# A change to a kernel

A Trainium2 kernel in raw Bass. Each change is traced through the code before it is run; then its result is given, and at the end why.

## The inputs

The reference program's inputs, by name, type and shape:

~~~text
x: float32 [2, 512, 512]
ctx_512: float32 [2, 1024, 128]
g_xattn: float32 [1]
g_ffn: float32 [1]
L0_xattn_Wq: float32 [2048, 512]
L0_xattn_w_kc_q: float32 [16, 128, 384]
L0_xattn_w_kc_kv: float32 [16, 128, 128]
L0_xattn_W_qr: float32 [16, 384, 64]
L0_xattn_W_kr: float32 [16, 128, 64]
L0_xattn_Wo: float32 [512, 2048]
L0_ffn_w1: float32 [2048, 512]
L0_ffn_g1: float32 [512]
L0_ffn_w2: float32 [2048, 512]
L0_ffn_g2: float32 [512]
L0_ffn_w3: float32 [512, 2048]
L0_ffn_g3: float32 [2048]
~~~

## The kernel

This version passes the check below. Parts that the changes do not touch are left out, as marked.

~~~python
from contextlib import ExitStack
import numpy as np
import concourse.bass as bass
from concourse import mybir
ALU = mybir.AluOpType
ACT = mybir.ActivationFunctionType
F32 = mybir.dt.float32
F32R = mybir.dt.float32r
BF16 = mybir.dt.bfloat16
FP8 = mybir.dt.float8e4
I32 = mybir.dt.int32
AX_X = mybir.AxisListType.X
P = 128
BATCH, SEQ, DIM = 2, 512, 512
LCTX, DC = 1024, 128
HEADS, HK, DCQ, R = 16, 128, 384, 64
FF = 2048
TOK = BATCH * SEQ
TT = TOK // P
ST = SEQ // P
LT = LCTX // P
DT = DIM // P
QT = DCQ // P
PAIRS = HEADS // 2
UNITS = 2 * HEADS
NF = 512
WPARTS = 4
WHALF = FF // 2
LN_EPS = 1e-05
RMS_EPS = 1e-08
QMAX = 127.0
MAGIC = 1.5 * 2.0 ** 23
ATANH_HALF = 0.5493061443340549
SCORE_STEP = {0: 0, 1: 1, 3: 2, 4: 3}
EXP_STEP = {s + 1: t for s, t in SCORE_STEP.items()}
INV_STEP = {s + 2: t for s, t in SCORE_STEP.items()}
PV_STEP = [[(1, 6)], [(1, 7)], [], [(0, 0), (0, 1)], [(0, 2)], [(0, 3)], [(0, 4)], [(0, 5)]]
ET_RING = 4
CTX_STEP = 2
WEIGHT_STEPS = {0: (3,), 1: (4,), 3: (0, 3, 6, 7)}
SIDE_STEPS = [(0, 1, 2, 4, 5, 6, 7), (1, 2, 3, 5, 6, 7), (0, 1, 2, 4, 5, 6, 7), (2, 5)]
# ... lines 42 to 53 left out
PROLOGUE_TASKS = [("m",), ("a",), ("k", 0, 0), ("k", 0, 1), ("q", 0), ("k", 1, 0), ("k", 1, 1)]
def orders(first, last):
    seq = [t for w in range(4) for _, t in sorted(side_tasks(w, first, last).items())]
    skip = ST if first else 0
    return {t: i + skip for i, t in enumerate(seq)}
ORDER = {"first": orders(True, False), "mid": orders(False, False), "last": orders(False, True)}
SIDE_PER_PAIR = len(ORDER["mid"])
SIDE_BASE = len(PROLOGUE_TASKS) - ST
HI_KINDS = ("q", "k", "b")
HI_ORDER = {v: {t: i for i, t in enumerate([t for t in o if t[0] in HI_KINDS])} for v, o in ORDER.items()}
HI_PER_PAIR = len(HI_ORDER["mid"])
HI_BASE = sum(t[0] in HI_KINDS for t in PROLOGUE_TASKS)
def side_index(p, variant, task):
    return SIDE_PER_PAIR * p + (SIDE_BASE + ORDER[variant][task])
def hi_index(p, variant, task):
    return HI_PER_PAIR * p + (HI_BASE + HI_ORDER[variant][task])
LN_VAR_DONE = 3
ROPE_DONE = 5
def build(nc, A):
    with ExitStack() as ctx:
        def sb(name, shape, dt=F32):
            return ctx.enter_context(nc.sbuf_tensor(name, shape, dt))
        def pst(name, shape, dt=F32):
            return ctx.enter_context(nc.psum_tensor(name, shape, dt))
        def sem(name):
            return ctx.enter_context(nc.semaphore(name))
# ... lines 80 to 82 left out
        wq8 = sb("wq8", [P, 3 * WPARTS, FF], FP8)
        E = sb("E", [P, 2, ST, LCTX])
# ... lines 85 to 90 left out
        g_tanh = small[:, 59:61]
# ... lines 92 to 100 left out
        def sa(name, shape, dt=F32):
            return att.enter_context(nc.sbuf_tensor(name, shape, dt))
# ... lines 103 to 130 left out
        qn12 = sb("qn12", [P, 2, 2, DIM], BF16)
        q12T = sb("q12T", [P, 2, 2, DT, P], BF16)
        y_f = sb("y_f", [P, 2, DIM])
        yg = sb("yg", [P, 2, 2, DIM])
        junk = sb("junk", [P, FF + DIM])
        sil = sb("sil", [P, 2, NF])
        h_f = sb("h_f", [P, 2, FF])
        hg = sb("hg", [P, 2, FF])
        qn3 = sb("qn3", [P, 2, FF], BF16)
        q3T = sb("q3T", [P, 2, FF // P, P], BF16)
        identb = sb("identb", [P, P], BF16)
        fs = sb("fs", [P, 128])
        f_atanh = fs[:, 0:3]
        f_scr = fs[:, 3:21]
        f_w127 = fs[:, 21:24]
        y_ms = fs[:, 24:26]
        y_rms = fs[:, 26:28]
        y_am = fs[:, 28:32]
        y_fac = fs[:, 32:36]
        y_deq = fs[:, 36:40]
        h_ms = fs[:, 40:42]
        h_rms = fs[:, 42:44]
        h_am4 = fs[:, 44:52]
        h_am = fs[:, 52:54]
        h_fac = fs[:, 54:56]
        h_deq = fs[:, 56:58]
        magic = fs[:, 58:59]
        f_mhalf = fs[:, 59:61]
        ln2_mv = fs[:, 64:80].rearrange("p (t c) -> p t c", c=2)
        ln2_rstd = fs[:, 80:88]
        ln2_eps = fs[:, 88:96]
        g_bc = E[:, 0, :, :].rearrange("p a b -> p (a b)")
        g12 = g_bc[:, 0:2 * DIM].rearrange("p (k d) -> p k d", k=2)
        g3 = g_bc[:, 2 * DIM:2 * DIM + FF]
# ... lines 165 to 167 left out
        ps_side = pst("ps_side", [P, NF])
        ps_s4 = ps_s[:, :, :].rearrange("p a (b c) -> p (a b) c", c=NF)
# ... lines 170 to 175 left out
        ld_qw, ld_kr, ld_bw, ld_g = (sem(n) for n in ("ld_qw", "ld_kr", "ld_bw", "ld_g"))
# ... lines 177 to 182 left out
        side_done, side_hi, side_freed = sem("side_done"), sem("side_hi"), sem("side_freed")
# ... lines 184 to 188 left out
        pool_passed, pe_passed = sem("pool_passed"), sem("pe_passed")
# ... lines 190 to 196 left out
        LAST_SIDE = SIDE_PER_PAIR * 7 + SIDE_BASE + len(ORDER["last"])
        def is0(p):
            return isinstance(p, int) and p == 0
        def next_unit(p, w):
            return (p, w + 1) if w < 3 else (p + 1, 0)
        def keys_index(p, variant, w):
            nw = (w + 1) % 4
            if nw == 1:
                if is0(p):
                    return len(PROLOGUE_TASKS) - 1
                return SIDE_PER_PAIR * p + (SIDE_BASE - SIDE_PER_PAIR + ORDER["mid"][("k", 1, 1)])
            return side_index(p, variant, ("k", 3, 1) if nw == 3 else ("q", nw // 2))
        y_ready, yg_ready, yam_ready, yms_ready, yms_scaled, yrms_ready, yfac_chain, q12_ready = (
            sem(n) for n in ("y_ready", "yg_ready", "yam_ready", "yms_ready", "yms_scaled", "yrms_ready",
                             "yfac_chain", "q12_ready"))
        t12_done, q12T_ready, gate_done, up_done, sil_done, h_done, hg_done, ham_ready = (
            sem(n) for n in ("t12_done", "q12T_ready", "gate_done", "up_done", "sil_done", "h_done", "hg_done",
                             "ham_ready"))
        hms_ready, hms_scaled, hrms_ready, hfac_chain, hround_done, q3_ready, t3_done, q3T_ready = (
            sem(n) for n in ("hms_ready", "hms_scaled", "hrms_ready", "hfac_chain", "hround_done", "q3_ready",
                             "t3_done", "q3T_ready"))
        mm3_done, out_done, stored, ffn_chain, atanh_dve, atanh_act, ln2_var, ln2_done = (
            sem(n) for n in ("mm3_done", "out_done", "stored", "ffn_chain", "atanh_dve", "atanh_act", "ln2_var",
                             "ln2_done"))
        HC = FF // NF
        YCH, HCH = 4, 4
        def ffn_steps(step, loop):
            step(-1, 1, prep=True)
            step(0, 0, mm=True, prep=True)
            step(1, 1, mm=True, prep=True, quant=True)
            step(2, 0, mm=True, prep=True, quant=True, out=True)
            with loop(1, 3) as j:
                for k in (1, 2):
                    step(2 * j + k, k % 2, mm=True, prep=True, quant=True, out=True)
            step(7, 1, mm=True, quant=True, out=True)
            step(8, 0, quant=True, out=True)
            step(9, 1, out=True)
        def x_tile(t):
            return x_sb[:, bass.ds(t, 1), :].rearrange("p o d -> p (o d)")
        def ffn_sp(sp):
            sp.wait_ge(et_done, LT * (UNITS - 1))
            sp.dma_start(g12[:, 0, :], A["g1"].partition_broadcast(P)).then_inc(ld_g, 16)
            sp.dma_start(g12[:, 1, :], A["g2"].partition_broadcast(P)).then_inc(ld_g, 16)
            sp.dma_start(g3, A["g3"].partition_broadcast(P)).then_inc(ld_g, 16)
            with sp.Fori(0, TT) as t:
                sp.wait_ge(out_done, t + 1)
                sp.dma_start(out_dram[:, bass.ds(t, 1), :], x_sb[:, bass.ds(t, 1), :]).then_inc(stored, 16)
            sp.wait_ge(stored, 16 * TT)
        def ffn_pool(pool):
            pool.wait_ge(ln2_var, 1)
            nc.gpsimd.tensor_tensor(ln2_rstd, ln2_eps, minus_half, ALU.pow).then_inc(ln2_done, 1)
            def inv_root(ms, scaled_sem, ready_sem, n, out, t):
                pool.sem_inc(pool_passed, 1)
                nc.gpsimd.tensor_scalar(ms, ms, 1.0 / n, RMS_EPS, ALU.mult, ALU.add).then_inc(scaled_sem, 1)
                pool.wait_ge(scaled_sem, t + 1)
                nc.gpsimd.tensor_tensor(out, ms, minus_half[:, 0:1], ALU.pow).then_inc(ready_sem, 1)
            def step(t, k, mm=False, prep=False, quant=False, out=False):
                for c in range(HC if mm else 1):
                    if mm:
                        cols = slice(c * NF, (c + 1) * NF)
                        if c == 0:
                            pool.wait_ge(ld_g, 48)
                            if not (isinstance(t, int) and t < 2):
                                pool.wait_ge(q3_ready, t - 1)
                        pool.wait_ge(h_done, 4 * t + (c + 1))
                        nc.gpsimd.tensor_tensor(hg[:, k, cols], h_f[:, k, cols], g3[:, cols], ALU.mult).then_inc(hg_done, 1)
                    if prep and c == 0:
                        pool.wait_ge(yms_ready, t + 2)
                        inv_root(y_ms[:, 1 - k:2 - k], yms_scaled, yrms_ready, DIM, y_rms[:, 1 - k:2 - k], t + 1)
                if mm:
                    pool.wait_ge(hms_ready, t + 1)
                    inv_root(h_ms[:, k:k + 1], hms_scaled, hrms_ready, FF, h_rms[:, k:k + 1], t)
            ffn_steps(step, pool.Fori)
        def ffn_pe(pe):
            pe.wait_ge(w_taken, 48)
            t12 = ps_ctx[:, :].bitcast(BF16).rearrange("p (i c s) -> p i c s", i=2, c=DT)
            t3 = ps_et[:, :, :].rearrange("p a b -> p (a b)").bitcast(BF16).rearrange("p (a c s) -> p a c s", a=2, c=8)
            def step(t, k, mm=False, prep=False, quant=False, out=False):
                for c in range(HC if mm else 0):
                    cols = slice(c * NF, (c + 1) * NF)
                    pe.wait_ge(q12T_ready, t + 1)
                    if not (isinstance(t, int) and t == 0 and c < 2):
                        pe.wait_ge(h_done, 4 * t + (c - 1))
                    pe.sem_inc(pe_passed, 1)
                    for i, done in ((0, gate_done), (1, up_done)):
                        for d in range(DT):
                            last = nc.tensor.matmul(ps_s4[:, 2 * i + c % 2, :], q12T[:, k, i, d, :],
                                                    wq8[:, DT * i + d, cols], start=(d == 0), stop=(d == DT - 1))
                        last.then_inc(done, 1)
                if prep:
                    pe.wait_ge(q12_ready, t + 2)
                    if not (isinstance(t, int) and t < 0):
                        pe.wait_ge(q12T_ready, t + 1)
                    for i in range(2):
                        for d in range(DT):
                            last = nc.tensor.transpose(t12[:, i, d, :], qn12[:, 1 - k, i, d * P:(d + 1) * P], identb[:, :])
                    last.then_inc(t12_done, 1)
                if out:
                    pe.wait_ge(q3_ready, t - 1)
                    if not (isinstance(t, int) and t < 3):
                        pe.wait_ge(q3T_ready, 2 * t - 4)
                    for a in range(2):
                        for c in range(8):
                            last = nc.tensor.transpose(t3[:, a, c, :], qn3[:, k, (8 * a + c) * P:(8 * a + c + 1) * P], identb[:, :])
                        last.then_inc(t3_done, 1)
                    pe.wait_ge(q3T_ready, 2 * t - 2)
                    if not (isinstance(t, int) and t < 3):
                        pe.wait_ge(out_done, t - 2)
                    pe.sem_inc(pe_passed, 1)
                    for f in range(FF // P):
                        last = nc.tensor.matmul(ps_side[:, :], q3T[:, k, f, :], wq8[:, 2 * DT + f // 4, (f % 4) * NF:(f % 4 + 1) * NF],
                                                start=(f == 0), stop=(f == FF // P - 1))
                    last.then_inc(mm3_done, 1)
            ffn_steps(step, pe.Fori)
        def ffn_act(act):
            act.wait_ge(atanh_dve, 4)
            nc.scalar.activation(f_scr[:, 3:6], f_scr[:, 0:3], ACT.Ln).then_inc(atanh_act, 1)
            act.wait_ge(atanh_dve, 5)
            nc.scalar.activation(f_scr[:, 6:9], f_atanh, ACT.Tanh).then_inc(atanh_act, 1)
            t12 = ps_ctx[:, :].bitcast(BF16)
            t3 = ps_et[:, :, :].rearrange("p a b -> p (a b)").bitcast(BF16).rearrange("p (a c) -> p a c", a=2)
            def step(t, k, mm=False, prep=False, quant=False, out=False):
                def silu(c):
                    act.wait_ge(gate_done, 4 * t + (c + 1))
                    nc.scalar.activation(sil[:, c % 2, :], ps_s4[:, c % 2, :], ACT.Silu,
                                         scale=y_deq[:, 2 * k:2 * k + 1]).then_inc(sil_done, 1)
                if mm:
                    silu(0)
                if prep:
                    if not (isinstance(t, int) and t < 0):
                        act.wait_ge(yms_ready, t + 1)
                    act.wait_ge(y_ready, t + 2)
                    nc.scalar.activation(junk[:, FF:], y_f[:, 1 - k, :], ACT.Square,
                                         accum_out=y_ms[:, 1 - k:2 - k]).then_inc(yms_ready, 1)
                if mm:
                    silu(1)
                    silu(2)
                if quant:
                    act.wait_ge(hfac_chain, HCH * t)
                    nc.scalar.activation(hg[:, 1 - k, :], hg[:, 1 - k, :], ACT.Identity, bias=magic,
                                         scale=h_fac[:, 1 - k:2 - k]).then_inc(hround_done, 1)
                if mm:
                    silu(3)
                if prep:
                    act.wait_ge(t12_done, t + 2)
                    copy_act(q12T[:, 1 - k, :, :, :].rearrange("p i c s -> p (i c s)"), t12).then_inc(q12T_ready, 1)
                if out:
                    for a in range(2):
                        act.wait_ge(t3_done, 2 * t + (a - 3))
                        copy_act(q3T[:, k, 8 * a:8 * a + 8, :].rearrange("p c s -> p (c s)"), t3[:, a, :]).then_inc(q3T_ready, 1)
                if mm:
                    if not (isinstance(t, int) and t < 1):
                        act.wait_ge(hms_ready, t)
                    act.wait_ge(h_done, 4 * t + 4)
                    nc.scalar.activation(junk[:, 0:FF], h_f[:, k, :], ACT.Square, accum_out=h_ms[:, k:k + 1]).then_inc(hms_ready, 1)
            ffn_steps(step, act.Fori)
        def ffn_dve(dve):
            count = [0]
            def link(ins):
                count[0] += 1
                ins.then_inc(ffn_chain, 1)
                dve.wait_ge(ffn_chain, count[0])
            one_m, arg = f_scr[:, 9:12], f_scr[:, 0:3]
            nc.vector.tensor_copy(identb[:, :], ident[:, :])
# ... lines 361 to 365 left out
            nc.vector.tensor_scalar(f_scr[:, 15:18], w_mean, 1.0, None, ALU.add).then_inc(atanh_dve, 1)
            dve.wait_ge(atanh_dve, 3)
            nc.vector.tensor_tensor(arg, f_scr[:, 15:18], f_scr[:, 12:15], ALU.mult).then_inc(atanh_dve, 1)
            for t in range(TT):
                last = nc.vector.bn_stats(ln_st[:, t, :], x_sb[:, t, :])
# ... lines 371 to 373 left out
            link(last)
            nc.vector.tensor_scalar(ln2_eps, ln2_mv[:, :, 1], LN_EPS, None, ALU.add).then_inc(ln2_var, 1)
            dve.wait_ge(atanh_act, 1)
            nc.vector.tensor_scalar(f_atanh, f_scr[:, 3:6], 0.5, None, ALU.mult).then_inc(atanh_dve, 1)
            link(nc.vector.tensor_tensor(f_scr[:, 15:18], f_scr[:, 15:18], one_m, ALU.mult))
            link(nc.vector.reciprocal(f_scr[:, 12:15], f_scr[:, 15:18]))
            dve.wait_ge(atanh_act, 2)
            link(nc.vector.tensor_tensor(f_scr[:, 6:9], w_mean, f_scr[:, 6:9], ALU.subtract))
            link(nc.vector.tensor_tensor(f_scr[:, 6:9], f_scr[:, 6:9], f_scr[:, 12:15], ALU.mult))
            link(nc.vector.tensor_tensor(f_atanh, f_atanh, f_scr[:, 6:9], ALU.add))
            link(nc.vector.tensor_scalar(f_atanh, f_atanh, 1.0 / QMAX, None, ALU.mult))
            link(nc.vector.tensor_scalar(f_w127, f_atanh, g_tanh[:, 1:2], None, ALU.mult))
            dve.wait_ge(ln2_done, 1)
            dve.wait_ge(ld_g, 48)
            def step(t, k, mm=False, prep=False, quant=False, out=False):
                n = 1 - k
                def product(c):
                    cols = slice(c * NF, (c + 1) * NF)
                    if c == 0 and not (isinstance(t, int) and t < 2):
                        dve.wait_ge(hms_ready, t - 1)
                        dve.wait_ge(hg_done, 4 * t - 4)
                    dve.wait_ge(up_done, 4 * t + (c + 1))
                    dve.wait_ge(sil_done, 4 * t + (c + 1))
                    nc.vector.scalar_tensor_tensor(h_f[:, k, cols], ps_s4[:, 2 + c % 2, :], y_deq[:, 2 * k + 1:2 * k + 2],
                                                   sil[:, c % 2, :], ALU.mult, ALU.mult).then_inc(h_done, 1)
                def chunk_max(c):
                    dve.wait_ge(hg_done, 4 * t + (c + 1))
                    nc.vector.tensor_reduce(h_am4[:, 4 * k + c:4 * k + c + 1], hg[:, k, c * NF:(c + 1) * NF], AX_X,
                                            ALU.max, apply_absolute_value=True).then_inc(ham_ready, 1)
                def prep_norm():
                    if not (isinstance(t, int) and t < 1):
                        dve.wait_ge(yms_ready, t)
                    nc.vector.tensor_scalar(y_f[:, n, :], x_tile(t + 1), fs[:, bass.ds(2 * t + 66, 1)],
                                            fs[:, bass.ds(t + 81, 1)], ALU.subtract, ALU.mult).then_inc(y_ready, 1)
                    dve.wait_ge(y_ready, t + 2)
                    nc.vector.tensor_tensor(yg[:, n, 0, :], y_f[:, n, :], g12[:, 0, :], ALU.mult)
                    nc.vector.tensor_tensor(yg[:, n, 1, :], y_f[:, n, :], g12[:, 1, :], ALU.mult).then_inc(yg_ready, 1)
                    dve.wait_ge(yg_ready, t + 2)
                    nc.vector.tensor_reduce(y_am[:, 2 * n:2 * n + 2], yg[:, n, :, :], AX_X, ALU.max,
                                            apply_absolute_value=True).then_inc(yam_ready, 1)
                def scales(am, rms, fac, deq, weight, chain, at):
                    def chained(i, ins):
                        ins.then_inc(chain, 1)
                        dve.wait_ge(chain, at + (i + 1))
                    chained(0, nc.vector.tensor_scalar(am, am, rms, 1e-4, ALU.mult, ALU.max))
                    chained(1, nc.vector.reciprocal(fac, am))
                    nc.vector.tensor_tensor(deq, am, weight, ALU.mult)
                    chained(2, nc.vector.tensor_scalar(fac, fac, rms, QMAX, ALU.mult, ALU.mult))
                def prep_quant():
                    dve.wait_ge(yrms_ready, t + 2)
                    dve.wait_ge(yam_ready, t + 2)
                    if not (isinstance(t, int) and t < 1):
                        dve.wait_ge(h_done, 4 * t)
                    scales(y_am[:, 2 * n:2 * n + 2], y_rms[:, n:n + 1], y_fac[:, 2 * n:2 * n + 2], y_deq[:, 2 * n:2 * n + 2],
                           f_atanh[:, 0:2], yfac_chain, YCH * t + YCH)
                    for i in range(2):
                        last = nc.vector.tensor_scalar(yg[:, n, i, :], yg[:, n, i, :], y_fac[:, 2 * n + i:2 * n + i + 1], MAGIC,
                                                       ALU.mult, ALU.add)
                    last.then_inc(yfac_chain, 1)
                    dve.wait_ge(yfac_chain, YCH * t + 2 * YCH)
                    nc.vector.tensor_scalar(qn12[:, n, :, :], yg[:, n, :, :], MAGIC, QMAX, ALU.subtract, ALU.min)\
                        .then_inc(q12_ready, 1)
                if mm:
                    product(0)
                if prep:
                    prep_norm()
                if mm:
                    product(1)
                    chunk_max(0)
                if quant:
                    dve.wait_ge(hrms_ready, t)
                    dve.wait_ge(ham_ready, 4 * t)
                    if not (isinstance(t, int) and t < 3):
                        dve.wait_ge(out_done, t - 2)
                    nc.vector.tensor_reduce(h_am[:, n:n + 1], h_am4[:, 4 * n:4 * n + 4], AX_X, ALU.max).then_inc(hfac_chain, 1)
                    dve.wait_ge(hfac_chain, HCH * t - (HCH - 1))
                    scales(h_am[:, n:n + 1], h_rms[:, n:n + 1], h_fac[:, n:n + 1], h_deq[:, n:n + 1], f_w127[:, 2:3],
                           hfac_chain, HCH * t - (HCH - 1))
                if mm:
                    product(2)
                    chunk_max(1)
                if prep:
                    prep_quant()
                if mm:
                    product(3)
                    chunk_max(2)
                if quant:
                    dve.wait_ge(hround_done, t)
                    if not (isinstance(t, int) and t < 3):
                        dve.wait_ge(t3_done, 2 * t - 4)
                    nc.vector.tensor_scalar(qn3[:, n, :], hg[:, n, :], MAGIC, QMAX, ALU.subtract, ALU.min).then_inc(q3_ready, 1)
                if mm:
                    chunk_max(3)
                if out:
                    dve.wait_ge(mm3_done, t - 1)
                    x = x_tile(t - 2)
                    nc.vector.scalar_tensor_tensor(x, ps_side[:, :], h_deq[:, k:k + 1], x, ALU.mult, ALU.add).then_inc(out_done, 1)
            ffn_steps(step, dve.Fori)
        def load_qw(sp, p):
            sp.dma_start(wq_s[:, :, :], A["wq"][bass.ds(p, 1)].rearrange("o h k d -> k (o h) d")).then_inc(ld_qw, 16)
            sp.dma_start(wkcq_s[:, :, :, :], A["wkcqT"][bass.ds(p, 1)].rearrange("o q h t k -> q (o h) t k")).then_inc(ld_qw, 16)
            sp.dma_start(wqr_s[:, :, :, :], A["wqr"][bass.ds(p, 1)].rearrange("o q h t r -> q (o h) t r")).then_inc(ld_qw, 16)
        def load_kr(sp, p):
            sp.dma_start(wkr_s[:, :, :], A["wkr"][bass.ds(p, 1)].rearrange("o h d r -> d (o h) r")).then_inc(ld_kr, 16)
        def sp_pair(sp, p, variant, part):
            if variant != "last":
                sp.wait_ge(side_done, 2 if is0(p) else SIDE_PER_PAIR * p + (SIDE_BASE - SIDE_PER_PAIR + ORDER["mid"][("a",)] + 1))
                load_qw(sp, p + 1)
                sp.wait_ge(wk_ready, 2 * p + 2)
# ... lines 483 to 508 left out
        def pool_unit(pool, p, w):
            for t in range(ST):
                e = E[:, w % 2, t, :]
                k = (w % 2) * ST + t
                pool.wait_ge(inv_done, 16 * p + (4 * w + t + 1))
                pool.sem_inc(pool_passed, 1)
                nc.gpsimd.tensor_scalar(e, e, rowinv[:, k:k + 1], 1.0, ALU.mult, ALU.mult).then_inc(scaled, 1)
        def pool_pair(pool, p, last=False):
            for w in range(4 - last):
                pool_unit(pool, *next_unit(p, w))
# ... lines 519 to 534 left out
        def side_matmuls(pe, p, variant, task, at=None):
# ... lines 536 to 674 left out
        def copy_act(out, in_):
            return nc.scalar.activation(out, in_, ACT.Copy)
        def side_high(act, p, variant, task, at=None):
# ... lines 678 to 690 left out
        def wk_high(act, h, ready):
            act.wait_ge(ld_kr, ready)
            copy_act(wk_hi[:, h, :, :], wkr_s[:, h, :].rearrange("p (o r) -> p o r", o=1).broadcast_to([P, 2, R]))\
                .then_inc(wkhi_ready, 1)
        def exp_tile(act, p, w, t):
            act.wait_ge(max_done, 16 * p + (4 * w + t + 1))
            k = (w % 2) * ST + t
            nc.scalar.activation(E[:, w % 2, t, :], ps_s[:, t % 2, :], ACT.Exp, bias=negmax[:, k:k + 1],
                                 accum_out=rowsum[:, k:k + 1]).then_inc(exp_done, 1)
        def ctx_high(act, p, w):
            act.wait_ge(pv_done, 32 * p + (8 * w + 8))
            copy_act(ctx_hi[:, w % 2, :], ps_ctx[:, :]).then_inc(ctxhi_done, 1)
        def sum_half(act, p, g, part):
            j, half = divmod(g, 2)
            if not (is0(p) and g == 0):
                act.wait_ge(w_taken, 6 * p + g)
            act.wait_ge(ld_w[half], 48 * p + 16 * (j + 1))
            at = part * 2 + (8 * j + half)
            nc.scalar.activation(w_neg[:, :], w_stage[:, half, :], ACT.Abs, accum_out=w_sum[:, bass.ds(at, 1)])\
                .then_inc(w_taken, 1)
# ... lines 711 to 763 left out
        def lo_part(out, full, hi):
            return nc.vector.tensor_tensor(out, full, hi.bitcast(F32), ALU.subtract)
        def side_low(dve, p, variant, task, at=None, hi_at=None):
# ... lines 767 to 790 left out
        def wk_low(dve, h, ready):
            dve.wait_ge(wkhi_ready, ready)
            nc.vector.tensor_tensor(wk_lo[:, h, :, :], wkr_s[:, h, :].rearrange("p (o r) -> p o r", o=1).broadcast_to([P, 2, R]),
                                    wk_hi[:, h, :, :].bitcast(F32), ALU.subtract).then_inc(wk_ready, 1)
        def max_tile(dve, p, w, t):
            dve.wait_ge(scores_done, 16 * p + (4 * w + t + 1))
            k = (w % 2) * ST + t
            nc.vector.tensor_reduce(negmax[:, k:k + 1], ps_s[:, t % 2, :], AX_X, ALU.max, negate=True).then_inc(max_done, 1)
        def inv_tile(dve, p, w, t):
            dve.wait_ge(exp_done, 16 * p + (4 * w + t + 1))
            k = (w % 2) * ST + t
            nc.vector.reciprocal(rowinv[:, k:k + 1], rowsum[:, k:k + 1]).then_inc(inv_done, 1)
        def ctx_low(dve, p, w):
            dve.wait_ge(ctxhi_done, 4 * p + (w + 1))
            lo_part(ctx_lo[:, w % 2, :], ps_ctx[:, :], ctx_hi[:, w % 2, :]).then_inc(ctx_done, 1)
        wq8_words = wq8[:, :, :].rearrange("p a b -> p (a b)").bitcast(I32)
        def quant_start(dve, p, g):
            j, half = divmod(g, 2)
            dve.wait_ge(w_taken, 6 * p + g)
            dve.wait_ge(ld_w[half], 48 * p + 16 * (j + 1))
            nc.vector.tensor_scalar(w_neg[:, :], w_stage[:, half, :], w_nthr[:, j:j + 1], None, ALU.is_lt)\
                .then_inc(w_neg_ready, 1)
        def quant_end(dve, p, g, part):
            j, half = divmod(g, 2)
            nc.vector.scalar_tensor_tensor(w_tern[:, :], w_stage[:, half, :], w_thr[:, j:j + 1], w_neg[:, :],
                                           ALU.is_gt, ALU.subtract, saturate=False).then_inc(w_tern_ready, 1)
            dve.wait_ge(w_tern_ready, 6 * p + (g - 24 + 1))
            at = part * (FF // 4) + (j * WPARTS * FF // 4 + half * WHALF // 4)
            nc.vector.tensor_copy(wq8_words[:, bass.ds(at, WHALF // 4)], w_tern[:, :].bitcast(I32)).then_inc(w_taken, 1)
# ... lines 820 to 847 left out
        def _(dve):
            count = [0]
            def link(ins):
                count[0] += 1
                ins.then_inc(dve_pro, 1)
                dve.wait_ge(dve_pro, count[0])
# ... lines 854 to 904 left out
            dve.wait_ge(thr_chain, 1)
            nc.vector.tensor_scalar(w_mean, w_mean, 1.0 / (DIM * FF), None, ALU.mult).then_inc(thr_chain, 1)
            dve.wait_ge(thr_chain, 2)
            nc.vector.tensor_scalar(w_thr, w_mean, RMS_EPS, ATANH_HALF, ALU.add, ALU.mult)
            nc.vector.tensor_scalar(w_nthr, w_mean, RMS_EPS, -ATANH_HALF, ALU.add, ALU.mult).then_inc(thr_chain, 1)
            dve.wait_ge(thr_chain, 3)
            with dve.Fori(4, 7) as p:
# ... lines 912 to 914 left out
            for s in range(ST):
                dve.wait_ge(side_done, LAST_SIDE + s + 1)
                x = x_sb[:, ST + s, :]
                nc.vector.scalar_tensor_tensor(x, ps_side[:, :], g_tanh[:, 0:1], x, ALU.mult, ALU.add).then_inc(side_freed, 1)
            ffn_dve(dve)
def trig_tables():
    inv_freq = (np.float32(1.0) / np.float32(10000.0) ** (np.arange(0, DC, 2, dtype=np.float32) / np.float32(DC))).astype(np.float32)
    freqs = np.arange(LCTX, dtype=np.float32)[:, None] * inv_freq[None, :]
    cos = np.repeat(np.cos(freqs), 2, axis=-1)
    sin = np.repeat(np.sin(freqs), 2, axis=-1)
    sin[:, :DC // 2] *= -1
    return np.stack([cos, sin]).astype(np.float32)
def kernel(**inputs):
# ... lines 928 to 949 left out
    aps = {k[3:]: nc.dram_tensor(k, v.shape, mybir.dt.from_np(v.dtype), kind="ExternalInput").ap() for k, v in arrays.items()}
    aps["out"] = nc.dram_tensor("out", (TOK, DIM), F32, kind="ExternalOutput").ap()
# ... lines 952 to 955 left out
~~~

## The check

Each version is built for the chip and then run in the instruction-level simulator with its race detector on. The run must end, and the outputs must be finite and agree with the reference within bounds. A version can fail by a data race, a semaphore race, a deadlock, NaN or inf, wrong values, a read of memory that it has not written, or a refusal by the build. The simulator fills memory that was never written with NaN and refuses most reads of bytes that still belong to an earlier tile. The race detector takes semaphore waits and drains, with what follows from them, as order. Queue order serves between TensorE's matmuls and transposes, except in the row-tile case below; on another engine it does not order a compute instruction's write after an earlier compute instruction's read, whatever the distance. It also counts as data races, when nothing orders them, two engines on one PSUM bank and 32-partition quadrant, reads included; two matmuls from different row tiles of one tiling mode into one bank and quadrant; and two Pool instructions in which different Q7 cores both read or both write the same 16 partitions, the cores being counted from each operand's start partition. A wait on an engine's compute instruction covers its earlier compute instructions. Most reads of SBUF or PSUM bytes last written under another tensor's name are refused, padding included.

## Change 1, to the kernel above

~~~diff
--- before.py
+++ after.py
@@ -158,7 +158,8 @@
         f_mhalf = fs[:, 59:61]
         ln2_mv = fs[:, 64:80].rearrange("p (t c) -> p t c", c=2)
         ln2_rstd = fs[:, 80:88]
-        ln2_eps = fs[:, 88:96]
+        ln2_nbias = fs[:, 88:96]
+        ln2_eps = fs[:, 96:104]
         g_bc = E[:, 0, :, :].rearrange("p a b -> p (a b)")
         g12 = g_bc[:, 0:2 * DIM].rearrange("p (k d) -> p k d", k=2)
         g3 = g_bc[:, 2 * DIM:2 * DIM + FF]
@@ -206,28 +207,32 @@
                     return len(PROLOGUE_TASKS) - 1
                 return SIDE_PER_PAIR * p + (SIDE_BASE - SIDE_PER_PAIR + ORDER["mid"][("k", 1, 1)])
             return side_index(p, variant, ("k", 3, 1) if nw == 3 else ("q", nw // 2))
-        y_ready, yg_ready, yam_ready, yms_ready, yms_scaled, yrms_ready, yfac_chain, q12_ready = (
+        y_ready, yg_ready, yam_ready, yms_ready, yms_scaled, yrms_ready, yfac_chain, q12_ready, ydeq_ready = (
             sem(n) for n in ("y_ready", "yg_ready", "yam_ready", "yms_ready", "yms_scaled", "yrms_ready",
-                             "yfac_chain", "q12_ready"))
+                             "yfac_chain", "q12_ready", "ydeq_ready"))
         t12_done, q12T_ready, gate_done, up_done, sil_done, h_done, hg_done, ham_ready = (
             sem(n) for n in ("t12_done", "q12T_ready", "gate_done", "up_done", "sil_done", "h_done", "hg_done",
                              "ham_ready"))
-        hms_ready, hms_scaled, hrms_ready, hfac_chain, hround_done, q3_ready, t3_done, q3T_ready = (
+        hms_ready, hms_scaled, hrms_ready, hfac_chain, hround_done, q3_ready, t3_done, et_free = (
             sem(n) for n in ("hms_ready", "hms_scaled", "hrms_ready", "hfac_chain", "hround_done", "q3_ready",
-                             "t3_done", "q3T_ready"))
-        mm3_done, out_done, stored, ffn_chain, atanh_dve, atanh_act, ln2_var, ln2_done = (
-            sem(n) for n in ("mm3_done", "out_done", "stored", "ffn_chain", "atanh_dve", "atanh_act", "ln2_var",
-                             "ln2_done"))
+                             "t3_done", "et_free"))
+        hdeq_ready = sem("hdeq_ready")
+        mm3_done, side_read, stored, ffn_chain, atanh_dve, atanh_act, ln2_var, ln2_done, ln2_bias = (
+            sem(n) for n in ("mm3_done", "side_read", "stored", "ffn_chain", "atanh_dve", "atanh_act", "ln2_var",
+                             "ln2_done", "ln2_bias"))
         HC = FF // NF
-        YCH, HCH = 4, 4
+        HCH = 4
+        TURN_AT, T3_AT = 0, (1, 2)
+        SIDE_READ0, ET_FREE0 = 1, 2
         def ffn_steps(step, loop):
-            step(-1, 1, prep=True)
-            step(0, 0, mm=True, prep=True)
-            step(1, 1, mm=True, prep=True, quant=True)
-            step(2, 0, mm=True, prep=True, quant=True, out=True)
+            step(-2, 0, norm=True)
+            step(-1, 1, norm=True, turn=True)
+            step(0, 0, mm=True, norm=True, turn=True)
+            step(1, 1, mm=True, norm=True, turn=True, quant=True)
             with loop(1, 3) as j:
-                for k in (1, 2):
-                    step(2 * j + k, k % 2, mm=True, prep=True, quant=True, out=True)
+                for k in (0, 1):
+                    step(2 * j + k, k, mm=True, norm=True, turn=True, quant=True, out=True)
+            step(6, 0, mm=True, turn=True, quant=True, out=True)
             step(7, 1, mm=True, quant=True, out=True)
             step(8, 0, quant=True, out=True)
             step(9, 1, out=True)
@@ -239,30 +244,34 @@
             sp.dma_start(g12[:, 1, :], A["g2"].partition_broadcast(P)).then_inc(ld_g, 16)
             sp.dma_start(g3, A["g3"].partition_broadcast(P)).then_inc(ld_g, 16)
             with sp.Fori(0, TT) as t:
-                sp.wait_ge(out_done, t + 1)
+                sp.wait_ge(side_read, t + (SIDE_READ0 + 1))
                 sp.dma_start(out_dram[:, bass.ds(t, 1), :], x_sb[:, bass.ds(t, 1), :]).then_inc(stored, 16)
             sp.wait_ge(stored, 16 * TT)
         def ffn_pool(pool):
             pool.wait_ge(ln2_var, 1)
             nc.gpsimd.tensor_tensor(ln2_rstd, ln2_eps, minus_half, ALU.pow).then_inc(ln2_done, 1)
+            pool.wait_ge(ld_g, 48)
             def inv_root(ms, scaled_sem, ready_sem, n, out, t):
                 pool.sem_inc(pool_passed, 1)
                 nc.gpsimd.tensor_scalar(ms, ms, 1.0 / n, RMS_EPS, ALU.mult, ALU.add).then_inc(scaled_sem, 1)
                 pool.wait_ge(scaled_sem, t + 1)
                 nc.gpsimd.tensor_tensor(out, ms, minus_half[:, 0:1], ALU.pow).then_inc(ready_sem, 1)
-            def step(t, k, mm=False, prep=False, quant=False, out=False):
+            def step(t, k, mm=False, norm=False, turn=False, quant=False, out=False):
                 for c in range(HC if mm else 1):
                     if mm:
                         cols = slice(c * NF, (c + 1) * NF)
-                        if c == 0:
-                            pool.wait_ge(ld_g, 48)
-                            if not (isinstance(t, int) and t < 2):
-                                pool.wait_ge(q3_ready, t - 1)
+                        if c == 0 and not (isinstance(t, int) and t < 2):
+                            pool.wait_ge(q3_ready, t - 1)
                         pool.wait_ge(h_done, 4 * t + (c + 1))
                         nc.gpsimd.tensor_tensor(hg[:, k, cols], h_f[:, k, cols], g3[:, cols], ALU.mult).then_inc(hg_done, 1)
-                    if prep and c == 0:
-                        pool.wait_ge(yms_ready, t + 2)
-                        inv_root(y_ms[:, 1 - k:2 - k], yms_scaled, yrms_ready, DIM, y_rms[:, 1 - k:2 - k], t + 1)
+                    if norm and c == 0:
+                        if not (isinstance(t, int) and t < 0):
+                            pool.wait_ge(q12_ready, t + 1)
+                        pool.wait_ge(y_ready, t + 3)
+                        for i in range(2):
+                            nc.gpsimd.tensor_tensor(yg[:, k, i, :], y_f[:, k, :], g12[:, i, :], ALU.mult).then_inc(yg_ready, 1)
+                        pool.wait_ge(yms_ready, t + 3)
+                        inv_root(y_ms[:, k:k + 1], yms_scaled, yrms_ready, DIM, y_rms[:, k:k + 1], t + 2)
                 if mm:
                     pool.wait_ge(hms_ready, t + 1)
                     inv_root(h_ms[:, k:k + 1], hms_scaled, hrms_ready, FF, h_rms[:, k:k + 1], t)
@@ -271,37 +280,38 @@
             pe.wait_ge(w_taken, 48)
             t12 = ps_ctx[:, :].bitcast(BF16).rearrange("p (i c s) -> p i c s", i=2, c=DT)
             t3 = ps_et[:, :, :].rearrange("p a b -> p (a b)").bitcast(BF16).rearrange("p (a c s) -> p a c s", a=2, c=8)
-            def step(t, k, mm=False, prep=False, quant=False, out=False):
-                for c in range(HC if mm else 0):
-                    cols = slice(c * NF, (c + 1) * NF)
-                    pe.wait_ge(q12T_ready, t + 1)
-                    if not (isinstance(t, int) and t == 0 and c < 2):
-                        pe.wait_ge(h_done, 4 * t + (c - 1))
-                    pe.sem_inc(pe_passed, 1)
-                    for i, done in ((0, gate_done), (1, up_done)):
-                        for d in range(DT):
-                            last = nc.tensor.matmul(ps_s4[:, 2 * i + c % 2, :], q12T[:, k, i, d, :],
-                                                    wq8[:, DT * i + d, cols], start=(d == 0), stop=(d == DT - 1))
-                        last.then_inc(done, 1)
-                if prep:
-                    pe.wait_ge(q12_ready, t + 2)
-                    if not (isinstance(t, int) and t < 0):
+            def step(t, k, mm=False, norm=False, turn=False, quant=False, out=False):
+                for c in range(HC):
+                    if mm:
+                        cols = slice(c * NF, (c + 1) * NF)
                         pe.wait_ge(q12T_ready, t + 1)
-                    for i in range(2):
-                        for d in range(DT):
-                            last = nc.tensor.transpose(t12[:, i, d, :], qn12[:, 1 - k, i, d * P:(d + 1) * P], identb[:, :])
-                    last.then_inc(t12_done, 1)
+                        if not (isinstance(t, int) and t == 0 and c < 2):
+                            pe.wait_ge(h_done, 4 * t + (c - 1))
+                        pe.sem_inc(pe_passed, 1)
+                        for i, done in ((0, gate_done), (1, up_done)):
+                            for d in range(DT):
+                                last = nc.tensor.matmul(ps_s4[:, 2 * i + c % 2, :], q12T[:, k, i, d, :],
+                                                        wq8[:, DT * i + d, cols], start=(d == 0), stop=(d == DT - 1))
+                            last.then_inc(done, 1)
+                    if turn and c == TURN_AT:
+                        pe.wait_ge(q12_ready, t + 2)
+                        if not (isinstance(t, int) and t < 0):
+                            pe.wait_ge(q12T_ready, t + 1)
+                        for i in range(2):
+                            for d in range(DT):
+                                last = nc.tensor.transpose(t12[:, i, d, :], qn12[:, 1 - k, i, d * P:(d + 1) * P], identb[:, :])
+                        last.then_inc(t12_done, 1)
+                    if out and c in T3_AT:
+                        a = T3_AT.index(c)
+                        if a == 0:
+                            pe.wait_ge(q3_ready, t - 1)
+                        pe.wait_ge(et_free, 2 * t + (a - 3 + ET_FREE0))
+                        for b in range(8):
+                            last = nc.tensor.transpose(t3[:, a, b, :], qn3[:, k, (8 * a + b) * P:(8 * a + b + 1) * P], identb[:, :])
+                        last.then_inc(t3_done, 1)
                 if out:
-                    pe.wait_ge(q3_ready, t - 1)
-                    if not (isinstance(t, int) and t < 3):
-                        pe.wait_ge(q3T_ready, 2 * t - 4)
-                    for a in range(2):
-                        for c in range(8):
-                            last = nc.tensor.transpose(t3[:, a, c, :], qn3[:, k, (8 * a + c) * P:(8 * a + c + 1) * P], identb[:, :])
-                        last.then_inc(t3_done, 1)
-                    pe.wait_ge(q3T_ready, 2 * t - 2)
-                    if not (isinstance(t, int) and t < 3):
-                        pe.wait_ge(out_done, t - 2)
+                    pe.wait_ge(et_free, 2 * t + (ET_FREE0 - 2))
+                    pe.wait_ge(side_read, t + (SIDE_READ0 - 2))
                     pe.sem_inc(pe_passed, 1)
                     for f in range(FF // P):
                         last = nc.tensor.matmul(ps_side[:, :], q3T[:, k, f, :], wq8[:, 2 * DT + f // 4, (f % 4) * NF:(f % 4 + 1) * NF],
@@ -313,37 +323,39 @@
             nc.scalar.activation(f_scr[:, 3:6], f_scr[:, 0:3], ACT.Ln).then_inc(atanh_act, 1)
             act.wait_ge(atanh_dve, 5)
             nc.scalar.activation(f_scr[:, 6:9], f_atanh, ACT.Tanh).then_inc(atanh_act, 1)
+            act.wait_ge(ln2_bias, 1)
             t12 = ps_ctx[:, :].bitcast(BF16)
             t3 = ps_et[:, :, :].rearrange("p a b -> p (a b)").bitcast(BF16).rearrange("p (a c) -> p a c", a=2)
-            def step(t, k, mm=False, prep=False, quant=False, out=False):
-                def silu(c):
-                    act.wait_ge(gate_done, 4 * t + (c + 1))
-                    nc.scalar.activation(sil[:, c % 2, :], ps_s4[:, c % 2, :], ACT.Silu,
-                                         scale=y_deq[:, 2 * k:2 * k + 1]).then_inc(sil_done, 1)
-                if mm:
-                    silu(0)
-                if prep:
+            def step(t, k, mm=False, norm=False, turn=False, quant=False, out=False):
+                if norm:
                     if not (isinstance(t, int) and t < 0):
-                        act.wait_ge(yms_ready, t + 1)
-                    act.wait_ge(y_ready, t + 2)
-                    nc.scalar.activation(junk[:, FF:], y_f[:, 1 - k, :], ACT.Square,
-                                         accum_out=y_ms[:, 1 - k:2 - k]).then_inc(yms_ready, 1)
-                if mm:
-                    silu(1)
-                    silu(2)
+                        act.wait_ge(yg_ready, 2 * t + 2)
+                    nc.scalar.activation(y_f[:, k, :], x_tile(t + 2), ACT.Identity, bias=fs[:, bass.ds(t + 90, 1)],
+                                         scale=fs[:, bass.ds(t + 82, 1)]).then_inc(y_ready, 1)
+                for c in range(HC):
+                    if mm:
+                        if c == 0:
+                            act.wait_ge(ydeq_ready, t + 1)
+                        act.wait_ge(gate_done, 4 * t + (c + 1))
+                        nc.scalar.activation(sil[:, c % 2, :], ps_s4[:, c % 2, :], ACT.Silu,
+                                             scale=y_deq[:, 2 * k:2 * k + 1]).then_inc(sil_done, 1)
+                    if norm and c == 0:
+                        if not (isinstance(t, int) and t < -1):
+                            act.wait_ge(yms_ready, t + 2)
+                        act.wait_ge(y_ready, t + 3)
+                        nc.scalar.activation(junk[:, FF:], y_f[:, k, :], ACT.Square,
+                                             accum_out=y_ms[:, k:k + 1]).then_inc(yms_ready, 1)
+                    if turn and c == TURN_AT:
+                        act.wait_ge(t12_done, t + 2)
+                        copy_act(q12T[:, 1 - k, :, :, :].rearrange("p i c s -> p (i c s)"), t12).then_inc(q12T_ready, 1)
+                    if out and c in T3_AT:
+                        a = T3_AT.index(c)
+                        act.wait_ge(t3_done, 2 * t + (a - 3))
+                        copy_act(q3T[:, k, 8 * a:8 * a + 8, :].rearrange("p c s -> p (c s)"), t3[:, a, :]).then_inc(et_free, 1)
                 if quant:
                     act.wait_ge(hfac_chain, HCH * t)
                     nc.scalar.activation(hg[:, 1 - k, :], hg[:, 1 - k, :], ACT.Identity, bias=magic,
                                          scale=h_fac[:, 1 - k:2 - k]).then_inc(hround_done, 1)
-                if mm:
-                    silu(3)
-                if prep:
-                    act.wait_ge(t12_done, t + 2)
-                    copy_act(q12T[:, 1 - k, :, :, :].rearrange("p i c s -> p (i c s)"), t12).then_inc(q12T_ready, 1)
-                if out:
-                    for a in range(2):
-                        act.wait_ge(t3_done, 2 * t + (a - 3))
-                        copy_act(q3T[:, k, 8 * a:8 * a + 8, :].rearrange("p c s -> p (c s)"), t3[:, a, :]).then_inc(q3T_ready, 1)
                 if mm:
                     if not (isinstance(t, int) and t < 1):
                         act.wait_ge(hms_ready, t)
@@ -377,15 +389,15 @@
             nc.vector.tensor_scalar(f_atanh, f_scr[:, 3:6], 0.5, None, ALU.mult).then_inc(atanh_dve, 1)
             link(nc.vector.tensor_tensor(f_scr[:, 15:18], f_scr[:, 15:18], one_m, ALU.mult))
             link(nc.vector.reciprocal(f_scr[:, 12:15], f_scr[:, 15:18]))
+            dve.wait_ge(ln2_done, 1)
+            nc.vector.scalar_tensor_tensor(ln2_nbias, ln2_mv[:, :, 0], -1.0, ln2_rstd, ALU.mult, ALU.mult).then_inc(ln2_bias, 1)
             dve.wait_ge(atanh_act, 2)
             link(nc.vector.tensor_tensor(f_scr[:, 6:9], w_mean, f_scr[:, 6:9], ALU.subtract))
             link(nc.vector.tensor_tensor(f_scr[:, 6:9], f_scr[:, 6:9], f_scr[:, 12:15], ALU.mult))
             link(nc.vector.tensor_tensor(f_atanh, f_atanh, f_scr[:, 6:9], ALU.add))
             link(nc.vector.tensor_scalar(f_atanh, f_atanh, 1.0 / QMAX, None, ALU.mult))
             link(nc.vector.tensor_scalar(f_w127, f_atanh, g_tanh[:, 1:2], None, ALU.mult))
-            dve.wait_ge(ln2_done, 1)
-            dve.wait_ge(ld_g, 48)
-            def step(t, k, mm=False, prep=False, quant=False, out=False):
+            def step(t, k, mm=False, norm=False, turn=False, quant=False, out=False):
                 n = 1 - k
                 def product(c):
                     cols = slice(c * NF, (c + 1) * NF)
@@ -400,74 +412,74 @@
                     dve.wait_ge(hg_done, 4 * t + (c + 1))
                     nc.vector.tensor_reduce(h_am4[:, 4 * k + c:4 * k + c + 1], hg[:, k, c * NF:(c + 1) * NF], AX_X,
                                             ALU.max, apply_absolute_value=True).then_inc(ham_ready, 1)
-                def prep_norm():
-                    if not (isinstance(t, int) and t < 1):
-                        dve.wait_ge(yms_ready, t)
-                    nc.vector.tensor_scalar(y_f[:, n, :], x_tile(t + 1), fs[:, bass.ds(2 * t + 66, 1)],
-                                            fs[:, bass.ds(t + 81, 1)], ALU.subtract, ALU.mult).then_inc(y_ready, 1)
-                    dve.wait_ge(y_ready, t + 2)
-                    nc.vector.tensor_tensor(yg[:, n, 0, :], y_f[:, n, :], g12[:, 0, :], ALU.mult)
-                    nc.vector.tensor_tensor(yg[:, n, 1, :], y_f[:, n, :], g12[:, 1, :], ALU.mult).then_inc(yg_ready, 1)
-                    dve.wait_ge(yg_ready, t + 2)
-                    nc.vector.tensor_reduce(y_am[:, 2 * n:2 * n + 2], yg[:, n, :, :], AX_X, ALU.max,
-                                            apply_absolute_value=True).then_inc(yam_ready, 1)
-                def scales(am, rms, fac, deq, weight, chain, at):
+                def scales(am, rms, fac, chain, at):
                     def chained(i, ins):
                         ins.then_inc(chain, 1)
                         dve.wait_ge(chain, at + (i + 1))
                     chained(0, nc.vector.tensor_scalar(am, am, rms, 1e-4, ALU.mult, ALU.max))
                     chained(1, nc.vector.reciprocal(fac, am))
-                    nc.vector.tensor_tensor(deq, am, weight, ALU.mult)
-                    chained(2, nc.vector.tensor_scalar(fac, fac, rms, QMAX, ALU.mult, ALU.mult))
-                def prep_quant():
-                    dve.wait_ge(yrms_ready, t + 2)
-                    dve.wait_ge(yam_ready, t + 2)
-                    if not (isinstance(t, int) and t < 1):
-                        dve.wait_ge(h_done, 4 * t)
-                    scales(y_am[:, 2 * n:2 * n + 2], y_rms[:, n:n + 1], y_fac[:, 2 * n:2 * n + 2], y_deq[:, 2 * n:2 * n + 2],
-                           f_atanh[:, 0:2], yfac_chain, YCH * t + YCH)
+                    ins = nc.vector.tensor_scalar(fac, fac, rms, QMAX, ALU.mult, ALU.mult)
+                    chained(2, ins)
+                def norm_max():
+                    dve.wait_ge(yg_ready, 2 * t + 6)
+                    nc.vector.tensor_reduce(y_am[:, 2 * k:2 * k + 2], yg[:, k, :, :], AX_X, ALU.max,
+                                            apply_absolute_value=True).then_inc(yam_ready, 1)
+                def norm_quant():
+                    dve.wait_ge(yrms_ready, t + 3)
+                    dve.wait_ge(yam_ready, t + 3)
+                    scales(y_am[:, 2 * k:2 * k + 2], y_rms[:, k:k + 1], y_fac[:, 2 * k:2 * k + 2], yfac_chain, 4 * t + 8)
                     for i in range(2):
-                        last = nc.vector.tensor_scalar(yg[:, n, i, :], yg[:, n, i, :], y_fac[:, 2 * n + i:2 * n + i + 1], MAGIC,
+                        last = nc.vector.tensor_scalar(yg[:, k, i, :], yg[:, k, i, :], y_fac[:, 2 * k + i:2 * k + i + 1], MAGIC,
                                                        ALU.mult, ALU.add)
                     last.then_inc(yfac_chain, 1)
-                    dve.wait_ge(yfac_chain, YCH * t + 2 * YCH)
-                    nc.vector.tensor_scalar(qn12[:, n, :, :], yg[:, n, :, :], MAGIC, QMAX, ALU.subtract, ALU.min)\
+                    dve.wait_ge(yfac_chain, 4 * t + 12)
+                    if not (isinstance(t, int) and t < 0):
+                        dve.wait_ge(t12_done, t + 1)
+                    nc.vector.tensor_scalar(qn12[:, k, :, :], yg[:, k, :, :], MAGIC, QMAX, ALU.subtract, ALU.min)\
                         .then_inc(q12_ready, 1)
+                def norm_deq():
+                    if mm:
+                        dve.wait_ge(h_done, 4 * t + 4)
+                    nc.vector.tensor_tensor(y_deq[:, 2 * k:2 * k + 2], y_am[:, 2 * k:2 * k + 2], f_atanh[:, 0:2], ALU.mult)\
+                        .then_inc(ydeq_ready, 1)
                 if mm:
+                    if not (isinstance(t, int) and t < 0):
+                        dve.wait_ge(ydeq_ready, t + 1)
                     product(0)
-                if prep:
-                    prep_norm()
+                if norm:
+                    norm_max()
                 if mm:
                     product(1)
                     chunk_max(0)
                 if quant:
                     dve.wait_ge(hrms_ready, t)
                     dve.wait_ge(ham_ready, 4 * t)
-                    if not (isinstance(t, int) and t < 3):
-                        dve.wait_ge(out_done, t - 2)
                     nc.vector.tensor_reduce(h_am[:, n:n + 1], h_am4[:, 4 * n:4 * n + 4], AX_X, ALU.max).then_inc(hfac_chain, 1)
                     dve.wait_ge(hfac_chain, HCH * t - (HCH - 1))
-                    scales(h_am[:, n:n + 1], h_rms[:, n:n + 1], h_fac[:, n:n + 1], h_deq[:, n:n + 1], f_w127[:, 2:3],
-                           hfac_chain, HCH * t - (HCH - 1))
+                    scales(h_am[:, n:n + 1], h_rms[:, n:n + 1], h_fac[:, n:n + 1], hfac_chain, HCH * t - (HCH - 1))
+                    if not (isinstance(t, int) and t < 2):
+                        dve.wait_ge(side_read, t + (SIDE_READ0 - 2))
+                    nc.vector.tensor_tensor(h_deq[:, n:n + 1], h_am[:, n:n + 1], f_w127[:, 2:3], ALU.mult).then_inc(hdeq_ready, 1)
                 if mm:
                     product(2)
                     chunk_max(1)
-                if prep:
-                    prep_quant()
+                if norm:
+                    norm_quant()
                 if mm:
                     product(3)
                     chunk_max(2)
+                if norm:
+                    norm_deq()
                 if quant:
                     dve.wait_ge(hround_done, t)
-                    if not (isinstance(t, int) and t < 3):
-                        dve.wait_ge(t3_done, 2 * t - 4)
                     nc.vector.tensor_scalar(qn3[:, n, :], hg[:, n, :], MAGIC, QMAX, ALU.subtract, ALU.min).then_inc(q3_ready, 1)
                 if mm:
                     chunk_max(3)
                 if out:
                     dve.wait_ge(mm3_done, t - 1)
+                    dve.wait_ge(hdeq_ready, t - 1)
                     x = x_tile(t - 2)
-                    nc.vector.scalar_tensor_tensor(x, ps_side[:, :], h_deq[:, k:k + 1], x, ALU.mult, ALU.add).then_inc(out_done, 1)
+                    nc.vector.scalar_tensor_tensor(x, ps_side[:, :], h_deq[:, k:k + 1], x, ALU.mult, ALU.add).then_inc(side_read, 1)
             ffn_steps(step, dve.Fori)
         def load_qw(sp, p):
             sp.dma_start(wq_s[:, :, :], A["wq"][bass.ds(p, 1)].rearrange("o h k d -> k (o h) d")).then_inc(ld_qw, 16)
@@ -915,7 +927,9 @@
             for s in range(ST):
                 dve.wait_ge(side_done, LAST_SIDE + s + 1)
                 x = x_sb[:, ST + s, :]
-                nc.vector.scalar_tensor_tensor(x, ps_side[:, :], g_tanh[:, 0:1], x, ALU.mult, ALU.add).then_inc(side_freed, 1)
+                nc.vector.scalar_tensor_tensor(x, ps_side[:, :], g_tanh[:, 0:1], x, ALU.mult, ALU.add)\
+                    .then_inc(side_freed if s < ST - 1 else side_read, 1)
+            dve.sem_inc(et_free, ET_FREE0)
             ffn_dve(dve)
 def trig_tables():
     inv_freq = (np.float32(1.0) / np.float32(10000.0) ** (np.arange(0, DC, 2, dtype=np.float32) / np.float32(DC))).astype(np.float32)
~~~

### Trace

1. The diff, in order.
- `ln2_nbias` takes fs columns 88:96; `ln2_eps` moves to 96:104.
- New semaphores `ydeq_ready`, `hdeq_ready`, `ln2_bias`. `q3T_ready` becomes `et_free`, and `out_done` becomes `side_read`, with offsets `SIDE_READ0, ET_FREE0 = 1, 2`.
- `ffn_steps`: norm runs two tokens ahead in steps -2..5, turn in -1..6, quant in 1..8, out in 2..9. The loop covers t = 2..5.
- SP waits on `side_read`. Pool takes `ld_g` early and makes `yg`.
- PE moves the turn to c=0 and the two `t3` halves to c=1 and c=2.
- ACT makes `y_f`. Silu, square, turn copy and t3 copy share one loop, and rounding follows it.
- DVE computes `ln2_nbias`, splits out the deq writes and drops several waits.
- The last attention residual increments `side_read`, then `dve.sem_inc(et_free, ET_FREE0)` follows.

2. Who writes the layer-norm columns before ACT reads them? fs is 128 wide, so 96:104 fits. Token t+2 needs bias column 88+(t+2) = t+90 and scale column 80+(t+2) = t+82, as coded. DVE waits `ln2_done, 1`, writes `ln2_nbias` and increments `ln2_bias`; ACT waits for it after its Tanh. DVE waits `atanh_act, 2` only afterwards, so startup has no cycle. The wait on `ln2_bias` also covers Pool's rstd through DVE.

3. Can ACT overwrite `y_f[:, k]` too soon? At t=0 it writes token 2 over token 0. `act.wait_ge(yg_ready, 2 * t + 2)` asks for 2, both of Pool's products of token 0. ACT's own square of token 0 was waited at step -1 by `yms_ready` >= 1. At t=5 the values are 12 and, at step 4, 6: token 5's products and square. Both readers are covered.

4. Is `y_ms[:, k]` free for the square's accumulator? Pool's pow on token t comes after `yg_ready`, so that wait alone does not cover it. In step t, however, ACT first waits `ydeq_ready, t + 1`; DVE's deq of token t follows its wait on that token's `yrms_ready`. The pow is therefore complete. Junk's write-after-write is held by `yms_ready, t + 2`.

5. Pool writes `yg` for token t+2. Token t's final reader is the `qn12` write, and `q12_ready, t + 1` counts it. `ld_g, 48` precedes all g12 reads. DVE's `yg_ready, 2 * t + 6` is two increments per token for t+3 tokens. The `yfac_chain` base 4t+8 gives 0 at t=-2, and the rounding reaches 4t+12 = 4. These counts agree.

6. Turn path. At t=-1 PE waits `q12_ready` >= 1, supplied by DVE step -2, then sets `t12_done` to 1; ACT copies and sets `q12T_ready` to 1. Step 0's first matmul waits for 1. DVE's overwrite of `qn12[:, 0]` at step 0 waits `t12_done, 1`. No cycle, and the slot is released properly.

7. Deq writes. `y_deq` for token 2 is written after `h_done` >= 4, and each product waited for its silu, so ACT's reads are over. At step 2 `ydeq_ready` >= 3 precedes the next `y_am` write. `h_deq` for token t-1 replaces token t-3; `side_read` reaches 1+(t-2) = t-1 after that output, which is the value waited for. `h_am` is protected by the previous out step's `hdeq_ready` wait.

8. DVE dropped `t3_done, 2 * t - 4` before writing `qn3[:, n]`. Does anything replace it? For t=3 the old reader is token 0's transposes. DVE's out in step 2 waited `mm3_done, 1`, a PE matmul after those transposes, and a wait on a compute instruction covers earlier compute instructions of its engine. That removal is harmless.

9. Now the `t3` ring at the first out step. The loop starts at j=1, k=0, so t=2 and the token is 0. `et_free` holds only the initial DVE credit of 2: its other increments are the ACT `q3T` copies, which exist only under `if out`, and no out step preceded t=2. At c=1, PE has a=0 and executes `pe.wait_ge(et_free, 2 * t + (a - 3 + ET_FREE0))`, i.e. 4 + (0 - 3 + 2) = 3. The counter is 2.

10. Who could supply the third increment? ACT's copy for a=0 at t=2: `act.wait_ge(t3_done, 2 * t + (a - 3))`, that is `t3_done` >= 1. `t3_done` is incremented by `last.then_inc(t3_done, 1)`, which PE issues after the transposes, which stand behind the wait for 3. PE waits for ACT's copy and the copy waits for PE's transpose.

11. Is the formula perhaps right under another count of the credit? After token u, `et_free` is 2 + 2(u+1). With u = t-3 that is 2t-2. Half a=0 waits for 2t-1 and half a=1 for 2t, always one copy that depends on the very half about to be transposed. The later wait `et_free, 2 * t + (ET_FREE0 - 2)` is 4 at t=2, exactly the credit of 2 plus two copies, so the credit is counted as read here. The old code asked for 2t-4 before both halves, or 2t-2 with the credit; the new value exceeds even this. `et_free` is a name created by this diff, so an unshown older line cannot increment it, and no added line does besides the two named.

12. Can PE reach that point? `q3_ready, 1` needs DVE step 1's quant: `hrms_ready` 1, `hfac_chain` 4, then ACT's `hround_done` 1 after silu(3). All are produced by step 1. PE's chunk 1 of step 2 needs `h_done` >= 8, from step 1. So it arrives and blocks. ACT stops at `t3_done` after silu(1), DVE lacks silu(2), and SP waits for `side_read` 2.

13. The last residual no longer increments `side_freed`. Its waiters may lie in the left-out attention tails (pe_last_out, sp_pair), which cannot be judged. `side_read` starts at 1, and PE's wait at t=2 is 1, which would pass.

14. Weighing: steps 2 to 8 show no unordered access before step 2 of the feed-forward part. The wait of step 9 cannot be satisfied on any schedule, since both of its possible sources are exhausted or behind it. The forecast is that the run stops with PE and ACT waiting on each other at t=2.

Verdict before the run: it deadlocks (chance of passing: 3 in 100).

### Result

The version deadlocked.

~~~text
DeadlockException: Deadlock detected!
simulate(): machine quiescent with 23 timeline(s) still parked — deadlock:
  core 0 I-3454: parked on SemWait { wait: SyncWait { sync_type: semaphore, id: 169, ant_name: Some("et_free"), wait_mode: sem_ge_reg, wait_value: None, wait_reg: Some("PE_tmp_3451") }, receive_overhead_ns: 29 }
  core 0 I-4932: parked on SemWait { wait: SyncWait { sync_type: semaphore, id: 168, ant_name: Some("t3_done"), wait_mode: sem_ge_reg, wait_value: None, wait_reg: Some("Activation_tmp_4929") }, receive_overhead_ns: 8 }
  core 0 I-6617: parked on SemWait { wait: SyncWait { sync_type: semaphore, id: 157, ant_name: Some("up_done"), wait_mode: sem_ge_reg, wait_value: None, wait_reg: Some("DVE_tmp_6614") }, receive_overhead_ns: 11 }
[cut]
~~~

## Trying a fix

Steps 9 to 11 found it: I-3454 is PE parked on `et_free`, I-4932 is ACT parked on `t3_done`. The wait must count the copy of half `a` of the previous token, 2(t - 3) + a + 1 plus the credit, so its offset is two too high.

~~~diff
--- before.py
+++ after.py
@@ -306,5 +306,5 @@
                         if a == 0:
                             pe.wait_ge(q3_ready, t - 1)
-                        pe.wait_ge(et_free, 2 * t + (a - 3 + ET_FREE0))
+                        pe.wait_ge(et_free, 2 * t + (a - 5 + ET_FREE0))
                         for b in range(8):
                             last = nc.tensor.transpose(t3[:, a, b, :], qn3[:, k, (8 * a + b) * P:(8 * a + b + 1) * P], identb[:, :])
~~~

At t=2 the two halves now ask for 1 and 2, which the credit of 2 supplies. Later values are the same half's copy of the previous token, already reached, so ACT has finished reading that bank. The wait for both copies before the `q3T` matmuls stays right. The remaining risk is a second fault behind the deadlock: the `side_freed` count in left-out lines, or an unordered access in the reordered steps. Recounting the printed waits found none. Chance of passing: 86 in 100.

The patched version passed the check.

The run confirms that the deadlock is gone and that the outputs agree with the reference; the patched version was not run on a chip. The patch cures the fault: each half again waits only for releases that do not depend on it. The split halves at c=1 and c=2 stay, so no part of the change is given up. The risk about `side_freed` rested on left-out lines, and no fault showed there.

## Why change 1 failed

The deciding rule, from the code, is that a wait must be reachable from increments that do not depend on it. The earlier kernel kept it by asking for `q3T_ready, 2 * t - 4`, skipped for t < 3, so that only copies of earlier tokens were demanded. A chip would hang too (not run there): the cycle lies in the program's own semaphore counts, and the Trainium skill's page "Debugging Trainium Hangs" lists unsatisfiable semaphore waits among the usual causes.

The trace in hindsight. The forecast was right, and steps 9 to 11 decided it. Step 12 does not name the wait at which DVE stops: the message has it parked on `up_done`, which `product` waits for before `sil_done`; at t=2, c=2 it needs 11, and only 10 up groups (`i` = 1) were issued.

Step 13 rested on left-out lines. The patched version keeps that `side_freed` change, so the check met no fault there. The same pass supports the closures of steps 2 to 8 in the simulator only. No second fault showed.

To carry over. When a slot-release semaphore is given an initial credit or its wait is rewritten with an offset, compute the wait for the first use of each slot and for a steady trip, and check that it can be reached by increments that do not depend on the instruction behind the wait: here the credit and the copies of earlier tokens.
